# A change to a kernel

A Trainium2 kernel in raw Bass. Each change is traced through the code before it is run; then its result is given, and at the end why.

## The inputs

From the reference program:

~~~python
kernel_name = 'mk_flamingo_gated_d1_seqx_r8_8587a5'
~~~

The reference program's inputs, by name, type and shape:

~~~text
x: float32 [16, 256, 128]
ctx_1024: float32 [16, 1601, 128]
g_xattn: float32 [1]
g_ffn: float32 [1]
L0_xattn_Wk: float32 [128, 128]
L0_xattn_Wv: float32 [128, 128]
L0_xattn_bv: float32 [128]
L0_xattn_Wq: float32 [128, 128]
L0_xattn_bq: float32 [128]
L0_xattn_Wo: float32 [128, 128]
L0_xattn_bo: float32 [128]
L0_ffn_router_w: float32 [8, 128]
L0_ffn_expert_gate: float32 [8, 128, 256]
L0_ffn_expert_up: float32 [8, 128, 256]
L0_ffn_expert_down: float32 [8, 256, 128]
L0_ffn_shared_gate: float32 [128, 256]
L0_ffn_shared_up: float32 [128, 256]
L0_ffn_shared_down: float32 [256, 128]
~~~

## The kernel

This version passes the check below. Parts that the changes do not touch are left out, as marked.

~~~python
import concourse.bass as bass
from concourse import mybir
from contextlib import ExitStack
F32 = mybir.dt.float32
F32R = mybir.dt.float32r
I32 = mybir.dt.int32
U32 = mybir.dt.uint32
ALU = mybir.AluOpType
ACT = mybir.ActivationFunctionType
AX = mybir.AxisListType
def flamingo_layer(nc, x, ctx_t, ctx_n, ctx_tail, gates, wq, wk, wv, wo_t, bq, bv, bo,
                   router_t, expert_gu, expert_down, shared_gu, shared_down, out):
    B, D, NK = ctx_t.shape
    T = x.shape[1] // 128
    NT = B * T
    E = router_t.shape[1]
    FF = expert_down.shape[1]
    FC = FF // 128
    BANK = 512
    KC = -(-NK // 128)
    KF = NK // 128
    KR = NK - KF * 128
    SB = -(-NK // BANK)
    NKP = NK + NK % 2
    HALF = 2 * BANK
    SCALE = float(D) ** -0.5
    EPS = 1e-5
    REGION = NT + 1
    NJ = NT + E - 1
    SPARE = NJ - NT
    ROWS = (E * REGION + SPARE) * 128
    SLOTS = -(-NJ // 4) * 4
    EARLY = 8
    DEPTH = 4
    assert D == 128 and T == 2 and SB == 4 and KC - KF == 1 and B % 2 == 0 and FC == 2 and EARLY % 2 == 0
    sorted_x = nc.dram_tensor("sorted_x", (ROWS, D), F32).ap()
    sorted_y = nc.dram_tensor("sorted_y", (NJ * 128, D), F32).ap()
    ctx = ExitStack()
    with ctx:
        def sb(name, shape, dt=F32):
            return ctx.enter_context(nc.sbuf_tensor(name, shape, dt))
        def pb(name, shape, dt=F32):
            return ctx.enter_context(nc.psum_tensor(name, shape, dt))
        X = sb("X", [128, B, T, D])
# ... lines 45 to 67 left out
        ones = sb("ones", [128, 128])
        zeros = sb("zeros", [128, 128])
        before = sb("before", [128, 128])
        powers = sb("powers", [128, 2, T])
# ... lines 72 to 88 left out
        region_f = sb("region_f", [128, T, E])
        top = sb("top", [128, 2, T])
# ... lines 91 to 93 left out
        seen = sb("seen", [128, T, E])
        place = sb("place", [128, T, E])
# ... lines 96 to 99 left out
        shift = sb("shift", [128, E])
        row_shift = sb("row_shift", [128, NT])
        row_of = sb("row_of", [128, NT], U32)
        e_top = sb("e_top", [128, T])
        score = sb("score", [128, T])
        xs = [sb(f"xs{i}", [128, T, D]) for i in range(2)]
        count_f = sb("count_f", [128, E])
# ... lines 107 to 131 left out
        ps_place = ps_q[:, 256:256 + T * E].rearrange("p (t e) -> p t e", e=E)
        ps_logit = ps_q[:, 256 + T * E:256 + 2 * T * E].rearrange("p (t e) -> p t e", e=E)
        ps_count = ps_q[:, 256 + 2 * T * E:256 + 2 * T * E + E]
# ... lines 135 to 148 left out
        S = {n: ctx.enter_context(nc.semaphore(n)) for n in names}
        def ring(name, n):
            return [ctx.enter_context(nc.semaphore(f"{name}{i}")) for i in range(n)]
        ctx_t_in = ring("ctx_t_in", 2)
        ctx_n_in = ring("ctx_n_in", 2)
        scattered = ring("scattered", 2)
# ... lines 155 to 157 left out
        block = ctx.enter_context(nc.Block())
        def wait(eng, name, count):
            if type(count) is int and count <= 0:
                return
            eng.wait_ge(S[name] if type(name) is str else name, count)
        def settle(eng):
            eng.sem_inc(S["settled"], 1)
        def over_batches(eng, step):
            def alone(b):
                step(b, b // 2, b % 2, lambda k: 0 <= b + k < B)
            for b in range(5):
                alone(b)
            with eng.Fori(2, B // 2 - 1) as i:
                step(2 * i + 1, i, 1, lambda k: True)
                step(2 * i + 2, i + 1, 0, lambda k: True)
            for b in range(B - 1, B + 3):
                alone(b)
        SEGMENTS = [(0, EARLY, 0, False), (EARLY, NJ, 0, True), (EARLY + NJ, NT - EARLY, EARLY, False)]
        def over_items(eng, count, step):
            def alone(m):
                step(m, m // DEPTH, m % DEPTH, lambda k: 0 <= m + k < count)
            looped = max(0, (count - 1) // DEPTH - 2)
            for m in range(2 * DEPTH):
                alone(m)
            if looped:
                with eng.Fori(2, 2 + looped) as i:
                    for k in range(DEPTH):
                        step(DEPTH * i + k, i, k, lambda n: True)
            for m in range(DEPTH * (2 + looped), count + 2):
                alone(m)
# ... lines 188 to 265 left out
        def _(pool):
# ... lines 267 to 292 left out
            def low_part(b, par):
                wait(pool, "ctx_hi_ready", b + 1)
                pool.tensor_tensor(ctx_lo[par][:, 0:NK], ctx_raw[par][:, 0:NK], ctx_hi[par][:, 0:NK].bitcast(F32),
                                   ALU.subtract).then_inc(S["ctx_lo_ready"], 1)
            def add_bias(b):
                wait(pool, "xn_ready", b + 1)
                settle(pool)
                pool.tensor_tensor(X[:, b, :, :], X[:, b, :, :],
                                   b_vo[:, :].rearrange("p (o d) -> p o d", o=1).to_broadcast([128, T, D]),
                                   ALU.add).then_inc(S["x_bias_ready"], 1)
            def scatter(b, half, par):
                wait(pool, "e_top_ready", b + 1)
                settle(pool)
                pool.tensor_scalar(e_top[:, :], e_top[:, :], 1.0, None, ALU.add).then_inc(S["score_part"], 1)
                wait(pool, "score_part", b + 1)
                pool.tensor_tensor(score[:, :], e_top[:, :], powers[:, 1, :], ALU.pow).then_inc(S["score_ready"], 1)
                wait(pool, "score_ready", b + 1)
                wait(pool, scattered[par], 16 * T * half)
                pool.tensor_tensor(xs[par][:, :, :], xn2[par][:, :, :],
                                   score[:, :].rearrange("p (t o) -> p t o", o=1).to_broadcast([128, T, D]),
# ... lines 313 to 319 left out
            def step(b, half, par, has):
                if has(-2):
                    reciprocal_std2(b - 2, par)
                if has(1):
                    reciprocal_std(b + 1, 1 - par)
                    low_part(b + 1, 1 - par)
                    add_bias(b + 1)
                if has(-3):
                    scatter(b - 3, half + (par - 3) // 2, 1 - par)
            reciprocal_std(0, 0)
            low_part(0, 0)
            pool.wait_ge(S["fold_ready"], 4)
            add_bias(0)
            over_batches(pool, step)
            pool.wait_ge(S["rows_final"], 1)
            for k in range(DEPTH):
                pool.wait_ge(y_sorted_out[k], 16 * len(range(k, NJ, DEPTH)))
# ... lines 337 to 341 left out
        def _(act):
# ... lines 343 to 348 left out
            def keep_xn_t(b):
                wait(act, "xt_done", b + 1)
                wait(act, "query_done", b)
                act.activation(xn_t[:, :], ps_q[:, 0:T * 128], ACT.Copy).then_inc(S["xt_ready"], 1)
            def query_high(b, par):
                wait(act, "query_done", b + 1)
                wait(act, "scores_done", 2 * SB * (b - 1))
                act.activation(q_hi[par][:, :], ps_q[:, T * 128:], ACT.Identity, bias=c_qk[:, 0:1]).then_inc(S["q_hi_ready"], 1)
# ... lines 357 to 363 left out
            def keep_turned(b, par, t, g):
                if t == 0:
                    wait(act, "pv_done", b - 1)
                wait(act, "turned_done", 4 * (T * b + t) + g + 1)
                act.activation(probs_t[par][:, 4 * g:4 * g + 4, t, :],
                               ps_t[0][:, :].rearrange("p (c q) -> p c q", c=4), ACT.Copy).then_inc(S["pt_act"], 1)
# ... lines 370 to 373 left out
            def keep_xn2_t(b):
                wait(act, "xn2_turned", b + 1)
                wait(act, "logits_done", b)
                act.activation(xn2_new[:, :], ps_q[:, 0:T * 128], ACT.Copy).then_inc(S["xn2_new_ready"], 1)
                act.activation(xn2_t[:, bass.ds(T * b, T), :], ps_q[:, 0:T * 128].rearrange("p (t q) -> p t q", t=T),
                               ACT.Copy).then_inc(S["xn2_t_ready"], 1)
            def exp_top(b, par):
                wait(act, "top_ready", b + 1)
                wait(act, "score_ready", b)
                act.activation(e_top[:, :], top[:, par, :], ACT.Exp, scale=-1.0).then_inc(S["e_top_ready"], 1)
            def step(b, half, par, has):
                if has(-1):
                    keep_turned(b - 1, 1 - par, 1, 0)
                    keep_turned(b - 1, 1 - par, 1, 2)
                if has(0):
                    exponentials(b, par, 0)
                if has(-3):
                    exp_top(b - 3, 1 - par)
                if has(1):
                    high_part(b + 1, half + (par + 1) // 2, 1 - par)
                if has(-2):
                    keep_xn2_t(b - 2)
                if has(0):
                    keep_turned(b, par, 0, 0)
                    keep_turned(b, par, 0, 2)
                if has(1):
                    keep_xn_t(b + 1)
                if has(0):
                    exponentials(b, par, 1)
                if has(1):
                    query_high(b + 1, 1 - par)
                if has(-1):
                    keep_o(b - 1)
            act.wait_ge(S["pad_ready"], 5)
            high_part(0, 0, 0)
            keep_xn_t(0)
            act.wait_ge(S["fold_ready"], 2)
            query_high(0, 0)
            over_batches(act, step)
            for base, count, _, _ in SEGMENTS:
                def item(m, group, k, has):
                    j = k % 2
                    if has(0):
                        wait(act, "gu_done", base + m + 1)
                        act.activation(silu[j][:, :], ps_gu[j][:, 0:FF], ACT.Silu).then_inc(S["silu_ready"], 1)
                    if has(-1):
                        wait(act, "hid_turned", base + m)
                        act.activation(hid_t[1 - j][:, :, :], ps_ht[1 - j][:, 0:FF].rearrange("p (c q) -> p c q", c=FC),
                                       ACT.Copy).then_inc(S["hid_t_ready"], 1)
                over_items(act, count, item)
        @block.vector
        def _(dve):
            for i in range(2):
                dve.memset(ctx_hi[i][:, NK:NKP].bitcast(F32), 0.0).then_inc(S["pad_ready"], 1)
                dve.memset(ctx_lo[i][:, NK:NKP].bitcast(F32), 0.0).then_inc(S["pad_ready"], 1)
            dve.memset(seen[:, :, :], 0.0).then_inc(S["pad_ready"], 1)
            def statistics(b, par):
                wait(dve, "stats_ready", b)
                settle(dve)
                for t in range(T):
                    last = dve.bn_stats(stats[:, t, :], X[:, b, t, :])
                last.then_inc(S["stats_part"], 1)
                wait(dve, "stats_part", b + 1)
                wait(dve, "xn_ready", b - 1)
                settle(dve)
                for t in range(T):
                    last = dve.bn_aggr(mv[:, par, t, :], stats[:, t, :])
                last.then_inc(S["stats_ready"], 1)
            def normalize(b, par):
                wait(dve, "rstd_ready", b + 1)
                wait(dve, "xt_done", b)
                for t in range(T):
                    last = dve.tensor_scalar(xn[:, t, :], X[:, b, t, :], mv[:, par, t, 0:1], rstd[:, par, t:t + 1],
                                             ALU.subtract, ALU.mult)
                last.then_inc(S["xn_ready"], 1)
            def part_max(b, t, k):
                tile = T * b + t
                lo, hi = ((0, HALF), (HALF, NK))[k]
                wait(dve, "scores_done", SB * tile + 2 * k + 2)
                dve.tensor_reduce(mx[:, t, k:k + 1], ps_s[:, lo:hi], AX.X, ALU.max, negate=True).then_inc(S["max_part"], 1)
                if k == 1:
                    wait(dve, "max_part", 2 * tile + 2)
                    dve.tensor_tensor(neg_max[:, t:t + 1], mx[:, t, 0:1], mx[:, t, 1:2], ALU.min).then_inc(S["neg_max_ready"], 1)
            def keep_turned(b, par, t, g):
                if t == 0:
                    wait(dve, "pv_done", b - 1)
                wait(dve, "turned_done", 4 * (T * b + t) + g + 1)
                if g == 1:
                    dve.tensor_copy(probs_t[par][:, 4:8, t, :], ps_t[1][:, :].rearrange("p (c q) -> p c q", c=4)).then_inc(S["pt_dve"], 1)
                else:
                    dve.tensor_copy(probs_t[par][0:KR, KF, t, :], ps_t[1][0:KR, 0:128]).then_inc(S["pt_dve"], 1)
            def query_low(b, par):
                wait(dve, "q_hi_ready", b + 1)
                dve.scalar_tensor_tensor(out=q_lo[par][:, :], in0=ps_q[:, T * 128:], scalar=c_qk[:, 0:1],
                                         in1=q_hi[par][:, :].bitcast(F32), op0=ALU.add, op1=ALU.subtract).then_inc(S["q_lo_ready"], 1)
            def result(b, par):
                wait(dve, "exp_done", 2 * T * b + 2 * T)
                wait(dve, "x2_ready", b)
                dve.tensor_tensor(den_sum[:, :], den[:, par, :, 0], den[:, par, :, 1], ALU.add).then_inc(S["den_part"], 1)
                wait(dve, "den_part", b + 1)
                dve.reciprocal(den_inv[:, :], den_sum[:, :]).then_inc(S["den_ready"], 1)
                wait(dve, "den_ready", b + 1)
                wait(dve, "proj_done", b + 1)
                wait(dve, "x_bias_ready", b + 1)
                for t in range(T):
                    last = dve.scalar_tensor_tensor(out=X[:, b, t, :], in0=ps_o[:, (T + t) * 128:(T + t + 1) * 128],
                                                    scalar=den_inv[:, t:t + 1], in1=X[:, b, t, :], op0=ALU.mult, op1=ALU.add)
                last.then_inc(S["x2_ready"], 1)
            def statistics2(b, par):
                wait(dve, "x2_ready", b + 1)
                wait(dve, "stats2_ready", b)
                settle(dve)
                for t in range(T):
                    last = dve.bn_stats(stats2[:, t, :], X[:, b, t, :])
                last.then_inc(S["stats2_part"], 1)
                wait(dve, "stats2_part", b + 1)
                wait(dve, "xn2_ready", b - 1)
                settle(dve)
                for t in range(T):
                    last = dve.bn_aggr(mv2[:, par, t, :], stats2[:, t, :])
                last.then_inc(S["stats2_ready"], 1)
# ... lines 495 to 502 left out
            def bcast(v):
                return v.rearrange("p (t o) -> p t o", o=1).to_broadcast([128, T, E])
            def find_top(b, par):
                wait(dve, "logits_done", b + 1)
                wait(dve, "e_top_ready", b - 1)
                dve.tensor_reduce(top[:, par, :], ps_logit, AX.X, ALU.max).then_inc(S["top_ready"], 1)
                wait(dve, "top_ready", b + 1)
                wait(dve, "route_step", 3 * b)
                dve.tensor_tensor(tie[:, :, :], ps_logit, bcast(top[:, par, :]), ALU.is_equal).then_inc(S["route_step"], 1)
            def choose(b, par):
                wait(dve, "route_step", 3 * b + 1)
                dve.tensor_tensor(tie[:, :, :], tie[:, :, :], rank_f[:, :, :], ALU.mult).then_inc(S["route_step"], 1)
                wait(dve, "route_step", 3 * b + 2)
                dve.tensor_reduce(first[:, :], tie[:, :, :], AX.X, ALU.max).then_inc(S["route_step"], 1)
                wait(dve, "route_step", 3 * b + 3)
                dve.tensor_tensor(onehot[:, par, :, :], tie[:, :, :], bcast(first[:, :]), ALU.is_equal).then_inc(S["onehot_ready"], 1)
                wait(dve, "onehot_ready", b + 1)
                wait(dve, "seen_step", b)
                dve.tensor_tensor(seen[:, 1, :], seen[:, 0, :], onehot[:, par, 0, :], ALU.add).then_inc(S["seen_ready"], 1)
            def find_place(b, par):
                wait(dve, "places_done", b + 1)
                wait(dve, "xn2_t_ready", b + 2 if type(b) is not int else min(b + 2, B))
                dve.tensor_tensor(place[:, :, :], ps_place, region_f[:, :, :], ALU.add).then_inc(S["place_step"], 1)
                wait(dve, "place_step", 3 * b + 1)
                dve.tensor_tensor(place[:, :, :], place[:, :, :], onehot[:, par, :, :], ALU.mult).then_inc(S["place_step"], 1)
                wait(dve, "place_step", 3 * b + 2)
                dve.tensor_reduce(row_f[:, :], place[:, :, :], AX.X, ALU.add).then_inc(S["place_step"], 1)
                wait(dve, "place_step", 3 * b + 3)
                wait(dve, scattered[par], 16 * T * b_half(b))
                dve.tensor_copy(row_new[par][:, :], row_f[:, :]).then_inc(S["row_ready"], 1)
                dve.tensor_tensor(seen[:, 0, :], seen[:, 1, :], onehot[:, par, 1, :], ALU.add).then_inc(S["seen_step"], 1)
                wait(dve, "row_ready", b + 1)
                settle(dve)
                dve.tensor_copy(onehots[:, bass.ds(T * b, T), :], onehot[:, par, :, :]).then_inc(S["kept_rows"], 1)
                dve.tensor_copy(rows[:, bass.ds(T * b, T)], row_f[:, :]).then_inc(S["kept_rows"], 1)
            halves = {}
            def b_half(b):
                return halves["place"]
            def step(b, half, par, has):
                halves["place"] = half + (par - 3) // 2
                if has(0):
                    part_max(b, 0, 0)
                if has(-1):
                    keep_turned(b - 1, 1 - par, 1, 1)
                if has(0):
                    part_max(b, 0, 1)
                if has(-1):
                    keep_turned(b - 1, 1 - par, 1, 3)
                if has(-2):
                    normalize2(b - 2, par)
                if has(1):
                    statistics(b + 1, 1 - par)
                    normalize(b + 1, 1 - par)
                if has(0):
                    part_max(b, 1, 0)
                    keep_turned(b, par, 0, 1)
                if has(-3):
                    find_place(b - 3, 1 - par)
                if has(-2):
                    find_top(b - 2, par)
                if has(0):
                    part_max(b, 1, 1)
                    keep_turned(b, par, 0, 3)
                if has(-2):
                    choose(b - 2, par)
                if has(1):
                    query_low(b + 1, 1 - par)
                if has(-1):
                    result(b - 1, 1 - par)
                    statistics2(b - 1, 1 - par)
            dve.wait_ge(S["ld_x"], 16)
            statistics(0, 0)
            normalize(0, 0)
            dve.wait_ge(S["ld_w"], 16 * 9)
            dve.tensor_copy(b_v_cols[:, :], b_v[:, 0:1].to_broadcast([128, 128])).then_inc(S["bias_cols"], 1)
            dve.wait_ge(S["fold_done"], 1)
            dve.tensor_scalar(m_qk[:, :], ps_o[:, 0:128], SCALE, None, ALU.mult).then_inc(S["fold_ready"], 1)
            dve.tensor_scalar(c_qk[:, :], ps_o[:, 384:385], SCALE, None, ALU.mult).then_inc(S["fold_ready"], 1)
            dve.wait_ge(S["gates_ready"], 1)
# ... lines 582 to 587 left out
            dve.tensor_copy(rank_f[:, :, :], rank_i[:, :, :]).then_inc(S["rank_ready"], 1)
            dve.tensor_copy(region_f[:, :, :], region_i[:, :, :]).then_inc(S["rank_ready"], 1)
            dve.tensor_copy(slot_f[:, :, :], slot_i[:, :, :]).then_inc(S["rank_ready"], 1)
            dve.wait_ge(S["rank_ready"], 3)
            dve.wait_ge(S["ld_x_rest"], 16)
            over_batches(dve, step)
            steps = [0]
            def table(op):
                wait(dve, "table_step", steps[0])
                op().then_inc(S["table_step"], 1)
                steps[0] += 1
            def by_slot(v):
                return v.to_broadcast([128, SLOTS, E])
            def by_expert(v):
                return v.rearrange("p (o e) -> p o e", o=1).to_broadcast([128, SLOTS, E])
            def slots(v):
                return v.rearrange("p (j o) -> p j o", o=1)
            def tables():
                dve.wait_ge(S["counted"], 1)
                dve.tensor_copy(count_i[:, :], ps_count).then_inc(S["table_ready"], 1)
                table(lambda: dve.tensor_copy(count_f[:, :], ps_count))
                table(lambda: dve.scalar_tensor_tensor(out=past[:, :, :], in0=by_slot(slot_f[:, :, :]), scalar=128.0,
                                                       in1=by_expert(count_f[:, :]), op0=ALU.mult, op1=ALU.is_lt))
                table(lambda: dve.tensor_reduce(tiles[:, :], past[:, :, :].rearrange("p j e -> p e j"), AX.X, ALU.add))
                table(lambda: dve.tensor_copy(tiles_end[:, 0:1], tiles[:, 0:1]))
                for e in range(1, E):
                    table(lambda: dve.tensor_tensor(tiles_end[:, e:e + 1], tiles_end[:, e - 1:e], tiles[:, e:e + 1], ALU.add))
                table(lambda: dve.tensor_tensor(past[:, :, :], by_slot(slot_f[:, :, :]), by_expert(tiles_end[:, :]), ALU.is_ge))
                table(lambda: dve.tensor_reduce(slot_expert[:, :], past[:, :, :], AX.X, ALU.add))
                table(lambda: dve.tensor_tensor(past[:, :, :], past[:, :, :], by_expert(tiles[:, :]), ALU.mult))
                table(lambda: dve.tensor_reduce(slot_base[:, :], past[:, :, :], AX.X, ALU.add))
                table(lambda: dve.scalar_tensor_tensor(out=slot_tile[:, :], in0=slot_expert[:, :], scalar=float(REGION),
                                                       in1=slot_base[:, :], op0=ALU.mult, op1=ALU.subtract))
                table(lambda: dve.tensor_tensor(slot_tile[:, :], slot_tile[:, :], slot_f[:, :, :].rearrange("p j o -> p (j o)"), ALU.add))
                table(lambda: dve.tensor_scalar(slot_expert[:, :], slot_expert[:, :], float(E - 1), None, ALU.min))
                dve.wait_ge(S["table_step"], steps[0])
                dve.tensor_copy(slot_tile_i[:, :], slot_tile[:, :]).then_inc(S["table_ready"], 1)
                dve.tensor_copy(slot_weight_i[:, :], slot_expert[:, :]).then_inc(S["table_ready"], 1)
            def result_rows():
                dve.wait_ge(S["kept_rows"], 2 * B)
                table(lambda: dve.tensor_tensor(shift[:, :], tiles_end[:, :], tiles[:, :], ALU.subtract))
                table(lambda: dve.scalar_tensor_tensor(out=shift[:, :], in0=shift[:, :], scalar=128.0, in1=region_f[:, 0, :],
                                                       op0=ALU.mult, op1=ALU.subtract))
                table(lambda: dve.tensor_tensor(onehots[:, :, :], onehots[:, :, :],
                                                shift[:, :].rearrange("p (o e) -> p o e", o=1).to_broadcast([128, NT, E]), ALU.mult))
                table(lambda: dve.tensor_reduce(row_shift[:, :], onehots[:, :, :], AX.X, ALU.add))
                table(lambda: dve.tensor_tensor(rows[:, :], rows[:, :], row_shift[:, :], ALU.add))
                dve.wait_ge(S["table_step"], steps[0])
                dve.tensor_copy(row_of[:, :], rows[:, :]).then_inc(S["rows_final"], 1)
            x_tiles = X[:, :, :, :].rearrange("p b t d -> p (b t) d")
            def stage_shared(n, tile, j, used):
                wait(dve, "gu_done", used)
                settle(dve)
                dve.tensor_copy(x_stage[j][:, :], xn2_t[:, tile, :]).then_inc(S["x_staged"], 1)
            def stage_sorted(m, j, used):
                wait(dve, "gu_done", used)
                wait(dve, "xs_turned", m + 1)
                dve.tensor_copy(x_stage[j][:, :], ps_x[j][:, 0:128]).then_inc(S["x_staged"], 1)
            def add_experts(n, par, pair):
                wait(dve, gathered[par], 16 * (pair + 1))
                wait(dve, "y_kept", NJ + n + 1)
                settle(dve)
                dve.scalar_tensor_tensor(out=x_tiles[:, n, :], in0=y_token[:, n, :], scalar=g_tanh[:, 1:2],
                                         in1=x_tiles[:, n, :], op0=ALU.mult, op1=ALU.add).then_inc(S["out_ready"], 1)
            def feed_forward(base, count, tile0, experts, finish):
                def item(m, group, k, has):
                    j = k % 2
                    if has(1):
                        if experts:
                            stage_sorted(m + 1, 1 - j, base + m)
                        else:
                            stage_shared(base + m + 1, tile0 + m + 1, 1 - j, base + m)
                    if has(0):
                        wait(dve, "silu_ready", base + m + 1)
                        dve.tensor_tensor(hid[j][:, :], ps_gu[j][:, FF:2 * FF], silu[j][:, :], ALU.mult).then_inc(S["hid_ready"], 1)
                    if has(-2):
                        wait(dve, "down_done", base + m - 1)
                        if experts:
                            wait(dve, y_sorted_out[(k - 2) % DEPTH], 16 * (group + (k - 2) // DEPTH))
                            dve.tensor_copy(y_sorted[(k - 2) % DEPTH][:, :], ps_y[j][:, 0:D]).then_inc(S["y_kept"], 1)
                        else:
                            settle(dve)
                            dve.scalar_tensor_tensor(out=x_tiles[:, tile0 + m - 2, :], in0=ps_y[j][:, 0:D], scalar=g_tanh[:, 1:2],
                                                     in1=x_tiles[:, tile0 + m - 2, :], op0=ALU.mult,
                                                     op1=ALU.add).then_inc(S["y_kept"], 1)
                    if finish and has(-2 * DEPTH):
                        add_experts(m - 2 * DEPTH, j, 2 * group - DEPTH + k // 2)
                if experts:
                    stage_sorted(0, 0, base)
                else:
                    stage_shared(base, tile0, 0, base)
                over_items(dve, count, item)
            feed_forward(*SEGMENTS[0], False)
            tables()
            feed_forward(*SEGMENTS[1], False)
            result_rows()
            feed_forward(*SEGMENTS[2], True)
            for n in range(NT - EARLY - 2 * DEPTH + 2, NT):
                add_experts(n, n % 2, n // 2)
        @block.tensor
        def _(pe):
# ... lines 689 to 694 left out
            def turn_x(b):
                wait(pe, "xn_ready", b + 1)
                wait(pe, "q_lo_ready", b)
                wait(pe, "route_step", 3 * (b - 3) + 1)
                for t in range(T):
                    last = pe.transpose(ps_q[:, t * 128:(t + 1) * 128], xn[:, t, :], ident[:, :])
                last.then_inc(S["xt_done"], 1)
            def query(b):
                wait(pe, "xt_ready", b + 1)
                pe.matmul(ps_q[:, T * 128:], m_qk[:, :], xn_t[:, :], start=True, stop=True).then_inc(S["query_done"], 1)
# ... lines 705 to 717 left out
            def turn_probs(b, t, g):
                tile = T * b + t
                if g % 2 == 0:
                    wait(pe, "exp_done", 2 * tile + g // 2 + 1)
                wait(pe, "pt_act" if g % 2 == 0 else "pt_dve", 2 * tile + g // 2)
                for c in range(4 * g, min(4 * g + 4, KC)):
                    n = min(128, NK - c * 128)
                    last = pe.transpose(ps_t[g % 2][0:n, (c % 4) * 128:(c % 4 + 1) * 128],
                                        probs[t][:, c * 128:c * 128 + n], ident[:, :])
                last.then_inc(S["turned_done"], 1)
            def weigh(b, half, par, chunks):
                tile = T * b + 1
                for c in chunks:
                    if c == 0:
                        wait(pe, ctx_n_in[par], 32 * half + 32)
                        wait(pe, "x2_ready", b)
                    if c % 4 == 0:
                        wait(pe, "pt_act" if c % 8 == 0 else "pt_dve", 2 * tile + c // 8 + 1)
                    n = min(128, NK - c * 128)
                    last = pe.matmul(ps_o[:, 0:T * 128], ctx_rows[par][0:n, c, :],
                                     probs_t[par][0:n, c, :, :].rearrange("p t q -> p (t q)"), start=(c == 0), stop=(c == KC - 1))
                if chunks[-1] == KC - 1:
                    last.then_inc(S["pv_done"], 1)
            def project(b):
                wait(pe, "o_ready", b + 1)
                for t in range(T):
                    last = pe.matmul(ps_o[:, (T + t) * 128:(T + t + 1) * 128], o_t[:, t * 128:(t + 1) * 128], w_vo[:, :],
                                     start=True, stop=True)
                last.then_inc(S["proj_done"], 1)
            def flat(v):
                return v.rearrange("p t e -> p (t e)")
            def places(b, par):
                wait(pe, "seen_ready", b + 1)
                pe.matmul(flat(ps_place), ones[:, :], flat(seen[:, :, :]), start=True, stop=False)
                pe.matmul(flat(ps_place), before[:, :], flat(onehot[:, par, :, :]), start=False, stop=True).then_inc(S["places_done"], 1)
            def turn_xn2(b, par):
                wait(pe, "xn2_ready", b + 1)
                for t in range(T):
                    last = pe.transpose(ps_q[:, t * 128:(t + 1) * 128], xn2[par][:, t, :], ident[:, :])
                last.then_inc(S["xn2_turned"], 1)
            def logits(b):
                wait(pe, "xn2_new_ready", b + 1)
                wait(pe, "xn2_t_ready", b + 1)
                wait(pe, "place_step", 3 * (b - 1) + 1)
                for t in range(T):
                    last = pe.matmul(ps_logit[:, t, :], xn2_new[:, t * 128:(t + 1) * 128], w_router[:, :], start=True, stop=True)
                last.then_inc(S["logits_done"], 1)
            def step(b, half, par, has):
                earlier = half + (par - 1) // 2
                for k in range(SB):
                    if has(0):
                        scores(b, par, 0, k)
                    if has(-1):
                        turn_probs(b - 1, 1, k)
                if has(-1):
                    weigh(b - 1, earlier, 1 - par, range(0, 7))
                if has(-3):
                    places(b - 3, 1 - par)
                if has(-2):
                    turn_xn2(b - 2, par)
                for k in range(SB):
                    if has(0):
                        scores(b, par, 1, k)
                        turn_probs(b, 0, k)
                    if k == 1 and has(-2):
                        logits(b - 2)
                if has(1):
                    turn_x(b + 1)
                if has(-1):
                    weigh(b - 1, earlier, 1 - par, range(7, 10))
                if has(1):
                    query(b + 1)
                if has(-1):
                    weigh(b - 1, earlier, 1 - par, range(10, KC))
                    project(b - 1)
            pe.wait_ge(S["matrix_ready"], 3)
            turn_x(0)
            pe.wait_ge(S["fold_ready"], 4)
            query(0)
            over_batches(pe, step)
            pe.wait_ge(S["seen_step"], B)
            pe.matmul(ps_count, ones[:, :], seen[:, 0, :], start=True, stop=True).then_inc(S["counted"], 1)
            pe.wait_ge(S["ld_ffn"], 16 * (3 + E))
            def turn_sorted(base, m, k, group):
                wait(pe, x_sorted_in[k], 16 * group + 16)
                wait(pe, "x_staged", base + m - 1)
                pe.transpose(ps_x[k % 2][:, 0:128], x_sorted[k][:, :], ident[:, :]).then_inc(S["xs_turned"], 1)
            expert_of = {n: pe.alloc_register(f"expert_of{n}") for n in range(-2, DEPTH)}
            for n in range(DEPTH):
                pe.reg_mov(expert_of[n], 0)
            for base, count, _, experts in SEGMENTS:
                def weights(k):
                    return pe.snap(expert_of[k], min_val=0, max_val=E - 1) if experts else E
                def item(m, group, k, has):
                    j = k % 2
                    if experts and has(1):
                        turn_sorted(base, m + 1, (k + 1) % DEPTH, group + (k + 1) // DEPTH)
                    if experts and k == 0:
                        for n in (-2, -1):
                            pe.reg_mov(expert_of[n], expert_of[n + DEPTH])
                        if has(0):
                            pe.load([expert_of[n] for n in range(DEPTH)], slot_weight_i[0:1, bass.ds(m, DEPTH)])
                    if has(0):
                        e = weights(k)
                        wait(pe, "x_staged", base + m + 1)
                        wait(pe, "hid_ready", base + m - 1)
                        if experts:
                            settle(pe)
                        pe.matmul(ps_gu[j], x_stage[j][:, :], w_gu[:, bass.ds(e * 2 * FF, 2 * FF)],
                                  start=True, stop=True).then_inc(S["gu_done"], 1)
                    if has(-1):
                        wait(pe, "hid_ready", base + m)
                        for c in range(FC):
                            last = pe.transpose(ps_ht[1 - j][:, c * 128:(c + 1) * 128], hid[1 - j][:, c * 128:(c + 1) * 128], ident[:, :])
                        last.then_inc(S["hid_turned"], 1)
                    if has(-2):
                        e = weights(k - 2)
                        wait(pe, "hid_t_ready", base + m - 1)
                        wait(pe, "y_kept", base + m - 3 if type(m) is not int or m > 2 else base)
                        if experts:
                            settle(pe)
                        for c in range(FC):
                            last = pe.matmul(ps_y[j][:, 0:D], hid_t[j][:, c, :], w_down[:, bass.ds((e * FC + c) * D, D)],
                                             start=(c == 0), stop=(c == FC - 1))
                        last.then_inc(S["down_done"], 1)
                if experts:
                    pe.wait_ge(S["table_ready"], 3)
                    turn_sorted(base, 0, 0, 0)
                over_items(pe, count, item)
def kernel(**inputs):
    import numpy as np
# ... lines 849 to 852 left out
    B, NK, D = ctx.shape
# ... lines 854 to 870 left out
    args = [nc.dram_tensor(k, v.shape, mybir.dt.from_np(v.dtype), kind="ExternalInput").ap() for k, v in arrays.items()]
    out = nc.dram_tensor("out", g["x"].shape, F32, kind="ExternalOutput").ap()
# ... lines 873 to 875 left out
~~~

## The check

Each version is built for the chip and then run in the instruction-level simulator with its race detector on. The run must end, and the outputs must be finite and agree with the reference within bounds. A version can fail by a data race, a semaphore race, a deadlock, NaN or inf, wrong values, a read of memory that it has not written, or a refusal by the build. The simulator fills memory that was never written with NaN and refuses most reads of bytes that still belong to an earlier tile. The race detector takes semaphore waits and drains, with what follows from them, as order. Queue order serves between TensorE's matmuls and transposes, except in the row-tile case below; on another engine it does not order a compute instruction's write after an earlier compute instruction's read, whatever the distance. It also counts as data races, when nothing orders them, two engines on one PSUM bank and 32-partition quadrant, reads included; two matmuls from different row tiles of one tiling mode into one bank and quadrant; and two Pool instructions in which different Q7 cores both read or both write the same 16 partitions, the cores being counted from each operand's start partition. A wait on an engine's compute instruction covers its earlier compute instructions. Most reads of SBUF or PSUM bytes last written under another tensor's name are refused, padding included.

## Change 1, to the kernel above

~~~diff
--- before.py
+++ after.py
@@ -30,7 +30,7 @@
     SPARE = NJ - NT
     ROWS = (E * REGION + SPARE) * 128
     SLOTS = -(-NJ // 4) * 4
-    EARLY = 8
+    EARLY = 14
     DEPTH = 4
     assert D == 128 and T == 2 and SB == 4 and KC - KF == 1 and B % 2 == 0 and FC == 2 and EARLY % 2 == 0
     sorted_x = nc.dram_tensor("sorted_x", (ROWS, D), F32).ap()
@@ -100,7 +100,7 @@
         shift = sb("shift", [128, E])
         row_shift = sb("row_shift", [128, NT])
         row_of = sb("row_of", [128, NT], U32)
-        e_top = sb("e_top", [128, T])
+        e_top = sb("e_top", [128, 2, T])
         score = sb("score", [128, T])
         xs = [sb(f"xs{i}", [128, T, D]) for i in range(2)]
         count_f = sb("count_f", [128, E])
@@ -162,7 +162,7 @@
             eng.wait_ge(S[name] if type(name) is str else name, count)
         def settle(eng):
             eng.sem_inc(S["settled"], 1)
-        def over_batches(eng, step):
+        def over_batches(eng, step, behind):
             def alone(b):
                 step(b, b // 2, b % 2, lambda k: 0 <= b + k < B)
             for b in range(5):
@@ -170,7 +170,7 @@
             with eng.Fori(2, B // 2 - 1) as i:
                 step(2 * i + 1, i, 1, lambda k: True)
                 step(2 * i + 2, i + 1, 0, lambda k: True)
-            for b in range(B - 1, B + 3):
+            for b in range(B - 1, B + behind):
                 alone(b)
         SEGMENTS = [(0, EARLY, 0, False), (EARLY, NJ, 0, True), (EARLY + NJ, NT - EARLY, EARLY, False)]
         def over_items(eng, count, step):
@@ -303,9 +303,9 @@
             def scatter(b, half, par):
                 wait(pool, "e_top_ready", b + 1)
                 settle(pool)
-                pool.tensor_scalar(e_top[:, :], e_top[:, :], 1.0, None, ALU.add).then_inc(S["score_part"], 1)
+                pool.tensor_scalar(e_top[:, par, :], e_top[:, par, :], 1.0, None, ALU.add).then_inc(S["score_part"], 1)
                 wait(pool, "score_part", b + 1)
-                pool.tensor_tensor(score[:, :], e_top[:, :], powers[:, 1, :], ALU.pow).then_inc(S["score_ready"], 1)
+                pool.tensor_tensor(score[:, :], e_top[:, par, :], powers[:, 1, :], ALU.pow).then_inc(S["score_ready"], 1)
                 wait(pool, "score_ready", b + 1)
                 wait(pool, scattered[par], 16 * T * half)
                 pool.tensor_tensor(xs[par][:, :, :], xn2[par][:, :, :],
@@ -330,7 +330,7 @@
             low_part(0, 0)
             pool.wait_ge(S["fold_ready"], 4)
             add_bias(0)
-            over_batches(pool, step)
+            over_batches(pool, step, 3)
             pool.wait_ge(S["rows_final"], 1)
             for k in range(DEPTH):
                 pool.wait_ge(y_sorted_out[k], 16 * len(range(k, NJ, DEPTH)))
@@ -379,8 +379,8 @@
                                ACT.Copy).then_inc(S["xn2_t_ready"], 1)
             def exp_top(b, par):
                 wait(act, "top_ready", b + 1)
-                wait(act, "score_ready", b)
-                act.activation(e_top[:, :], top[:, par, :], ACT.Exp, scale=-1.0).then_inc(S["e_top_ready"], 1)
+                wait(act, "score_ready", b - 1)
+                act.activation(e_top[:, par, :], top[:, par, :], ACT.Exp, scale=-1.0).then_inc(S["e_top_ready"], 1)
             def step(b, half, par, has):
                 if has(-1):
                     keep_turned(b - 1, 1 - par, 1, 0)
@@ -409,7 +409,13 @@
             keep_xn_t(0)
             act.wait_ge(S["fold_ready"], 2)
             query_high(0, 0)
-            over_batches(act, step)
+            over_batches(act, step, 1)
+            def finish(m):
+                if m == 4:
+                    keep_xn2_t(B - 1)
+                elif m == 6:
+                    exp_top(B - 2, 0)
+                    exp_top(B - 1, 1)
             for base, count, _, _ in SEGMENTS:
                 def item(m, group, k, has):
                     j = k % 2
@@ -420,6 +426,8 @@
                         wait(act, "hid_turned", base + m)
                         act.activation(hid_t[1 - j][:, :, :], ps_ht[1 - j][:, 0:FF].rearrange("p (c q) -> p c q", c=FC),
                                        ACT.Copy).then_inc(S["hid_t_ready"], 1)
+                    if base == 0:
+                        finish(m)
                 over_items(act, count, item)
         @block.vector
         def _(dve):
@@ -519,10 +527,11 @@
                 wait(dve, "onehot_ready", b + 1)
                 wait(dve, "seen_step", b)
                 dve.tensor_tensor(seen[:, 1, :], seen[:, 0, :], onehot[:, par, 0, :], ALU.add).then_inc(S["seen_ready"], 1)
+            def add_region(b):
+                wait(dve, "places_done", b + 1)
+                wait(dve, "xn2_t_ready", b + 2 if type(b) is not int or b < B - 2 else b + 1)
+                dve.tensor_tensor(place[:, :, :], ps_place, region_f[:, :, :], ALU.add).then_inc(S["place_step"], 1)
             def find_place(b, par):
-                wait(dve, "places_done", b + 1)
-                wait(dve, "xn2_t_ready", b + 2 if type(b) is not int else min(b + 2, B))
-                dve.tensor_tensor(place[:, :, :], ps_place, region_f[:, :, :], ALU.add).then_inc(S["place_step"], 1)
                 wait(dve, "place_step", 3 * b + 1)
                 dve.tensor_tensor(place[:, :, :], place[:, :, :], onehot[:, par, :, :], ALU.mult).then_inc(S["place_step"], 1)
                 wait(dve, "place_step", 3 * b + 2)
@@ -540,8 +549,12 @@
                 return halves["place"]
             def step(b, half, par, has):
                 halves["place"] = half + (par - 3) // 2
+                if has(-2):
+                    result(b - 2, par)
                 if has(0):
                     part_max(b, 0, 0)
+                if has(-2):
+                    statistics2(b - 2, par)
                 if has(-1):
                     keep_turned(b - 1, 1 - par, 1, 1)
                 if has(0):
@@ -553,6 +566,8 @@
                 if has(1):
                     statistics(b + 1, 1 - par)
                     normalize(b + 1, 1 - par)
+                if has(-3):
+                    add_region(b - 3)
                 if has(0):
                     part_max(b, 1, 0)
                     keep_turned(b, par, 0, 1)
@@ -567,9 +582,6 @@
                     choose(b - 2, par)
                 if has(1):
                     query_low(b + 1, 1 - par)
-                if has(-1):
-                    result(b - 1, 1 - par)
-                    statistics2(b - 1, 1 - par)
             dve.wait_ge(S["ld_x"], 16)
             statistics(0, 0)
             normalize(0, 0)
@@ -590,7 +602,7 @@
             dve.tensor_copy(slot_f[:, :, :], slot_i[:, :, :]).then_inc(S["rank_ready"], 1)
             dve.wait_ge(S["rank_ready"], 3)
             dve.wait_ge(S["ld_x_rest"], 16)
-            over_batches(dve, step)
+            over_batches(dve, step, 1)
             steps = [0]
             def table(op):
                 wait(dve, "table_step", steps[0])
@@ -602,18 +614,21 @@
                 return v.rearrange("p (o e) -> p o e", o=1).to_broadcast([128, SLOTS, E])
             def slots(v):
                 return v.rearrange("p (j o) -> p j o", o=1)
-            def tables():
+            def count_tiles():
                 dve.wait_ge(S["counted"], 1)
                 dve.tensor_copy(count_i[:, :], ps_count).then_inc(S["table_ready"], 1)
                 table(lambda: dve.tensor_copy(count_f[:, :], ps_count))
                 table(lambda: dve.scalar_tensor_tensor(out=past[:, :, :], in0=by_slot(slot_f[:, :, :]), scalar=128.0,
                                                        in1=by_expert(count_f[:, :]), op0=ALU.mult, op1=ALU.is_lt))
                 table(lambda: dve.tensor_reduce(tiles[:, :], past[:, :, :].rearrange("p j e -> p e j"), AX.X, ALU.add))
+            def sum_tiles():
                 table(lambda: dve.tensor_copy(tiles_end[:, 0:1], tiles[:, 0:1]))
                 for e in range(1, E):
                     table(lambda: dve.tensor_tensor(tiles_end[:, e:e + 1], tiles_end[:, e - 1:e], tiles[:, e:e + 1], ALU.add))
+            def find_experts():
                 table(lambda: dve.tensor_tensor(past[:, :, :], by_slot(slot_f[:, :, :]), by_expert(tiles_end[:, :]), ALU.is_ge))
                 table(lambda: dve.tensor_reduce(slot_expert[:, :], past[:, :, :], AX.X, ALU.add))
+            def find_tiles():
                 table(lambda: dve.tensor_tensor(past[:, :, :], past[:, :, :], by_expert(tiles[:, :]), ALU.mult))
                 table(lambda: dve.tensor_reduce(slot_base[:, :], past[:, :, :], AX.X, ALU.add))
                 table(lambda: dve.scalar_tensor_tensor(out=slot_tile[:, :], in0=slot_expert[:, :], scalar=float(REGION),
@@ -623,17 +638,45 @@
                 dve.wait_ge(S["table_step"], steps[0])
                 dve.tensor_copy(slot_tile_i[:, :], slot_tile[:, :]).then_inc(S["table_ready"], 1)
                 dve.tensor_copy(slot_weight_i[:, :], slot_expert[:, :]).then_inc(S["table_ready"], 1)
-            def result_rows():
+            def shift_rows():
                 dve.wait_ge(S["kept_rows"], 2 * B)
                 table(lambda: dve.tensor_tensor(shift[:, :], tiles_end[:, :], tiles[:, :], ALU.subtract))
                 table(lambda: dve.scalar_tensor_tensor(out=shift[:, :], in0=shift[:, :], scalar=128.0, in1=region_f[:, 0, :],
                                                        op0=ALU.mult, op1=ALU.subtract))
                 table(lambda: dve.tensor_tensor(onehots[:, :, :], onehots[:, :, :],
                                                 shift[:, :].rearrange("p (o e) -> p o e", o=1).to_broadcast([128, NT, E]), ALU.mult))
+            def find_rows():
                 table(lambda: dve.tensor_reduce(row_shift[:, :], onehots[:, :, :], AX.X, ALU.add))
                 table(lambda: dve.tensor_tensor(rows[:, :], rows[:, :], row_shift[:, :], ALU.add))
                 dve.wait_ge(S["table_step"], steps[0])
                 dve.tensor_copy(row_of[:, :], rows[:, :]).then_inc(S["rows_final"], 1)
+            def finish(m):
+                if m == 1:
+                    result(B - 1, 1)
+                    statistics2(B - 1, 1)
+                elif m == 2:
+                    add_region(B - 2)
+                    find_place(B - 2, 0)
+                elif m == 3:
+                    normalize2(B - 1, 1)
+                elif m == 5:
+                    find_top(B - 1, 1)
+                    choose(B - 1, 1)
+                elif m == 7:
+                    add_region(B - 1)
+                    find_place(B - 1, 1)
+                elif m == 9:
+                    count_tiles()
+                elif m == 10:
+                    sum_tiles()
+                elif m == 11:
+                    find_experts()
+                elif m == 12:
+                    find_tiles()
+                elif m == 14:
+                    shift_rows()
+                elif m == 15:
+                    find_rows()
             x_tiles = X[:, :, :, :].rearrange("p b t d -> p (b t) d")
             def stage_shared(n, tile, j, used):
                 wait(dve, "gu_done", used)
@@ -649,17 +692,17 @@
                 settle(dve)
                 dve.scalar_tensor_tensor(out=x_tiles[:, n, :], in0=y_token[:, n, :], scalar=g_tanh[:, 1:2],
                                          in1=x_tiles[:, n, :], op0=ALU.mult, op1=ALU.add).then_inc(S["out_ready"], 1)
-            def feed_forward(base, count, tile0, experts, finish):
+            def feed_forward(base, count, tile0, experts, adds):
                 def item(m, group, k, has):
                     j = k % 2
-                    if has(1):
-                        if experts:
-                            stage_sorted(m + 1, 1 - j, base + m)
-                        else:
-                            stage_shared(base + m + 1, tile0 + m + 1, 1 - j, base + m)
                     if has(0):
                         wait(dve, "silu_ready", base + m + 1)
                         dve.tensor_tensor(hid[j][:, :], ps_gu[j][:, FF:2 * FF], silu[j][:, :], ALU.mult).then_inc(S["hid_ready"], 1)
+                    if has(2):
+                        if experts:
+                            stage_sorted(m + 2, j, base + m + 1)
+                        else:
+                            stage_shared(base + m + 2, tile0 + m + 2, j, base + m + 1)
                     if has(-2):
                         wait(dve, "down_done", base + m - 1)
                         if experts:
@@ -670,17 +713,18 @@
                             dve.scalar_tensor_tensor(out=x_tiles[:, tile0 + m - 2, :], in0=ps_y[j][:, 0:D], scalar=g_tanh[:, 1:2],
                                                      in1=x_tiles[:, tile0 + m - 2, :], op0=ALU.mult,
                                                      op1=ALU.add).then_inc(S["y_kept"], 1)
-                    if finish and has(-2 * DEPTH):
+                    if base == 0:
+                        finish(m)
+                    if adds and has(-2 * DEPTH):
                         add_experts(m - 2 * DEPTH, j, 2 * group - DEPTH + k // 2)
-                if experts:
-                    stage_sorted(0, 0, base)
-                else:
-                    stage_shared(base, tile0, 0, base)
+                for m in range(2):
+                    if experts:
+                        stage_sorted(m, m, base)
+                    else:
+                        stage_shared(base + m, tile0 + m, m, base)
                 over_items(dve, count, item)
             feed_forward(*SEGMENTS[0], False)
-            tables()
             feed_forward(*SEGMENTS[1], False)
-            result_rows()
             feed_forward(*SEGMENTS[2], True)
             for n in range(NT - EARLY - 2 * DEPTH + 2, NT):
                 add_experts(n, n % 2, n // 2)
@@ -767,6 +811,8 @@
                 for k in range(SB):
                     if has(0):
                         scores(b, par, 0, k)
+                    if k == 0 and has(-2):
+                        project(b - 2)
                     if has(-1):
                         turn_probs(b - 1, 1, k)
                 if has(-1):
@@ -781,22 +827,33 @@
                         turn_probs(b, 0, k)
                     if k == 1 and has(-2):
                         logits(b - 2)
+                if has(-1):
+                    weigh(b - 1, earlier, 1 - par, range(7, 10))
                 if has(1):
                     turn_x(b + 1)
                 if has(-1):
-                    weigh(b - 1, earlier, 1 - par, range(7, 10))
+                    weigh(b - 1, earlier, 1 - par, range(10, KC))
                 if has(1):
                     query(b + 1)
-                if has(-1):
-                    weigh(b - 1, earlier, 1 - par, range(10, KC))
-                    project(b - 1)
             pe.wait_ge(S["matrix_ready"], 3)
             turn_x(0)
             pe.wait_ge(S["fold_ready"], 4)
             query(0)
-            over_batches(pe, step)
-            pe.wait_ge(S["seen_step"], B)
-            pe.matmul(ps_count, ones[:, :], seen[:, 0, :], start=True, stop=True).then_inc(S["counted"], 1)
+            over_batches(pe, step, 1)
+            def finish(m):
+                if m == 0:
+                    project(B - 1)
+                elif m == 1:
+                    places(B - 2, 0)
+                elif m == 3:
+                    turn_xn2(B - 1, 1)
+                elif m == 4:
+                    logits(B - 1)
+                elif m == 6:
+                    places(B - 1, 1)
+                elif m == 8:
+                    pe.wait_ge(S["seen_step"], B)
+                    pe.matmul(ps_count, ones[:, :], seen[:, 0, :], start=True, stop=True).then_inc(S["counted"], 1)
             pe.wait_ge(S["ld_ffn"], 16 * (3 + E))
             def turn_sorted(base, m, k, group):
                 wait(pe, x_sorted_in[k], 16 * group + 16)
@@ -810,8 +867,6 @@
                     return pe.snap(expert_of[k], min_val=0, max_val=E - 1) if experts else E
                 def item(m, group, k, has):
                     j = k % 2
-                    if experts and has(1):
-                        turn_sorted(base, m + 1, (k + 1) % DEPTH, group + (k + 1) // DEPTH)
                     if experts and k == 0:
                         for n in (-2, -1):
                             pe.reg_mov(expert_of[n], expert_of[n + DEPTH])
@@ -830,6 +885,8 @@
                         for c in range(FC):
                             last = pe.transpose(ps_ht[1 - j][:, c * 128:(c + 1) * 128], hid[1 - j][:, c * 128:(c + 1) * 128], ident[:, :])
                         last.then_inc(S["hid_turned"], 1)
+                    if experts and has(2):
+                        turn_sorted(base, m + 2, (k + 2) % DEPTH, group + (k + 2) // DEPTH)
                     if has(-2):
                         e = weights(k - 2)
                         wait(pe, "hid_t_ready", base + m - 1)
@@ -840,9 +897,12 @@
                             last = pe.matmul(ps_y[j][:, 0:D], hid_t[j][:, c, :], w_down[:, bass.ds((e * FC + c) * D, D)],
                                              start=(c == 0), stop=(c == FC - 1))
                         last.then_inc(S["down_done"], 1)
+                    if base == 0:
+                        finish(m)
                 if experts:
                     pe.wait_ge(S["table_ready"], 3)
-                    turn_sorted(base, 0, 0, 0)
+                    for m in range(2):
+                        turn_sorted(base, m, m, 0)
                 over_items(pe, count, item)
 def kernel(**inputs):
     import numpy as np
~~~

### Trace

1. The diff in order.
- EARLY goes 8 to 14, which resizes SEGMENTS.
- `e_top` becomes [128, 2, T]; `scatter` and `exp_top` index it by par, and the `score_ready` wait drops from b to b - 1.
- `over_batches` takes `behind`: pool 3, the others 1.
- ACT, DVE and PE get `finish(m)`, called from items with base == 0.
- `add_region` is split out of `find_place` and moved earlier.
- `result` and `statistics2` move from has(-1) at the end of a step to has(-2) near its start. `project` moves the same way on PE, and `weigh` is reordered.
- The table code is cut into pieces. Staging and `turn_sorted` run two items ahead.

2. Which batch work is left for `finish`? The last step is now b = B, par 0. On DVE it runs result(B-2), statistics2(B-2), keep_turned for B-1, normalize2(B-2), add_region(B-3), find_place(B-3), find_top(B-2) and choose(B-2). Remaining are result, statistics2, normalize2, find_top and choose for B-1, and add_region and find_place for B-2 and B-1. The branches m = 1, 2, 3, 5, 7 name all of them. On ACT, exp_top(B-2), exp_top(B-1) and keep_xn2_t(B-1) are named. On PE, project(B-1), places(B-2), places(B-1), turn_xn2(B-1) and logits(B-1) are named. The coverage by name is complete.

3. `e_top` slots: exp_top(b) writes slot par, last read by the pow of scatter(b-2). `wait(act, "score_ready", b - 1)` covers scatter 0..b-2. find_top(b) overwrites `top[par]`, read by exp_top(b-2), and waits `e_top_ready` b - 1. For `score`, one Pool chain with `score_ready` waits remains. This closes.

4. `result` one step later: `weigh(b-1)` restarts ps_o at c == 0 with `wait(pe, "x2_ready", b)`, b being the batch weighed. In step b that is x2_ready >= b - 1, so result(b-2) is done. DVE issues result(b-2) first in step b, and PE issues project(b-2) after scores(b,0,0), before turn_probs and weigh. There is no cycle: scores(b,0,0) would need only work of earlier steps, though `scores` is left out. `den[par]` is rewritten by exponentials(b), which need neg_max of b; DVE issues that after result(b-2) with waits between. This closes as far as printed.

5. `add_region(b-3)` in step b waits xn2_t_ready b - 1, meaning keep_xn2_t(b-2). ACT reaches that after exponentials(b,0), which need part_max(b,0,1), already issued ahead of add_region on DVE. logits(b-2) on PE waits place_step 3(b-3)+1, which add_region gives. No cycle. For the tail, add_region(B-2) waits xn2_t_ready B-1, supplied by ACT in step B; add_region(B-1) waits B, supplied by ACT m = 4.

6. First feed-forward trips. DVE stages items 0 and 1 with gu_done 0. At m = 0: silu_ready 1, then stage item 2 into slot 0 after gu_done 1. At m = 1: silu 2, stage 3 after gu_done 2, result(B-1) after proj_done B, which PE gives at its m = 0. At m = 2: down_done 1 comes from PE m = 2 after hid_t_ready 1 from ACT m = 1. PE m = 1 places(B-2) waits seen_ready B-1, given by choose(B-2) in step B. DVE therefore reaches find_place(B-2, 0) at m = 2.

7. Inside `find_place`: `wait(dve, scattered[par], 16 * T * b_half(b))` precedes `tensor_copy(row_new[par]...)`. Does b_half still return the right value outside `step`? It returns `halves["place"]`, set only by `halves["place"] = half + (par - 3) // 2` in `step`. In the old tail, step B+1 (half B/2, par 1) gave B/2 - 1, and step B+2 (half B/2+1, par 0) gave B/2 - 1. Now the last assignment is in step B: B/2 + (-3)//2 = B/2 - 2, correct for batch B-3 only. `finish` assigns nothing.

8. Numbers with T = 2: find_place(B-2, 0) waits scattered[0] >= 32*(B/2-2). Parity 0 batches 0, 2, ..., B-4 are B/2 - 1 scatters, so the wait covers through B-6. The scatter of B-4 used row_new[0] and is not covered. The right count is 32*(B/2-1).

9. Is B-4's scatter ordered with DVE some other way? Pool's `wait(pool, scattered[par], 16 * T * half)` for scatter(B-2) covers B-4, but it stands after `e_top_ready` B-1, and ACT issues exp_top(B-2) only at its m = 6. Even then DVE waits on nothing behind it before m = 2. scatter(B-3) waits only on scattered[1]. Waits by DVE on Pool results (rstd, bias) cover Pool instructions, not the reads of B-4's scatter DMA; the Trainium skill's DMA page gives the full completion count as the only sign that a transfer is finished. The DMA lines of `scatter` and the body of `normalize2` are left out, but the passing code's own wait before this write guards this buffer. The same shortfall occurs at m = 7 for row_new[1] and batch B-3.

10. The item loop: with count = 14, looped = 13//4 - 2 = 1, so m = 8..11 go through `eng.Fori(2, 3)`, perhaps as expressions rather than ints (`type(m) is not int` elsewhere shows the distinction). `finish(m)` tests `m == 8` on PE and `m == 9`, `10`, `11` on DVE. If such a comparison is false, `counted`, count_tiles, sum_tiles and find_experts are never emitted. find_tiles at m = 12 would then read `past` and `tiles` unwritten, and `table_ready` would stop at 2 while PE waits for 3. If the comparison is truthy, PE would emit project(B-1) again. What the comparison yields is builder behaviour not shown. Either way this shows up in execution after m = 2.

11. Sorted staging: turn_sorted(m+2) waits x_staged base + m + 1, the staging of item m, which last read ps_x[m % 2]. stage_sorted(m+2) waits gu_done base+m+1, which frees slot j. The last turns and stagings obey has(2). This closes.

12. Weighing: the stale half count leaves the DVE write of row_new[0] unordered against the scatter DMA of batch B-4, on every schedule, at DVE item 2. The item loop's skipped table work is a second fault, met later as an unwritten read or a hang; it would come first only if the build rejected it. The forecast is a data race on `row_new`.

Verdict before the run: it fails with a data race (chance of passing: 4 in 100).

### Result

The version failed with a data race.

~~~text
RaceCondition: Single-core race (core 0)
WRITE(row_new0) without proper synchronization with prior op READ(row_new0) that updates scattered0 to 208, but this WRITE only waited on scattered0 >= 192.
Prior Instruction I-924 :  PL DMACopy out=[dt.float32@sorted_x_set:[[128, 34688], [1, 128]]] in=[dt.float32@xs0_set:[[256, 128], [1, 128]], dt.uint32@row_new0_set:[[2, 128], [1, 1]], R[Pool_last_index_922]] queue=qPoolDynamic mode=Copy oob_is_err=True cce_op=AluOpType.bypass single_packet=False ant_dge_precooked=False  update:S[scattered0]+=16
Current Instruction I-2625 : DVE TensorCopy wait:S[scattered0]>=192 out=[dt.uint32@row_new0_set:[[2, 128], [1, 2]]] in=[dt.float32@row_f_set:[[2, 128], [1, 2]]]  update:S[row_ready]++1
~~~

## Trying a fix

Steps 7 and 8 found it: `scattered0 >= 192` on the DVE write is the stale count for B = 16; the DMACopy reaching 208 belongs to batch 12. Both tail calls need 224. Step 10's doubt about the untraced `finish` numbers is met too, by unrolling the first segment.

~~~diff
--- before.py
+++ after.py
@@ -177,5 +177,5 @@
             def alone(m):
                 step(m, m // DEPTH, m % DEPTH, lambda k: 0 <= m + k < count)
-            looped = max(0, (count - 1) // DEPTH - 2)
+            looped = max(0, (count - 1) // DEPTH - 2) if count > EARLY else 0
             for m in range(2 * DEPTH):
                 alone(m)
@@ -652,4 +652,5 @@
                 dve.tensor_copy(row_of[:, :], rows[:, :]).then_inc(S["rows_final"], 1)
             def finish(m):
+                halves["place"] = B // 2 - 1
                 if m == 1:
                     result(B - 1, 1)
~~~

Seven scatters per parity, 32 * 7 = 224, now precede each tail write of `row_new`; those scatters need no later DVE item, so no cycle arises. Items 8 to 11 of the 14 are plain ints, so every `finish` branch is emitted once, at the price of more instructions. The main risk is left out: PSUM views of `ps_y` or `ps_x` may share the bank of `ps_o` or `ps_q` with the deferred tail work. Chance of passing: 77 in 100.

The patched version passed the check.

The pass bears out that resetting `halves["place"]` in `finish` cures the race. That the new wait adds no more order than needed follows from the count, not from the pass: 224 is what the seven earlier scatters of each parity give. The patched version was not run on a chip. The unrolling, which gives up the first segment's hardware loop, was not tested alone and may be needless. "at the price of more instructions" is false of the items: the one-trip loop also held items 8 to 11 once. The PSUM risk was a guess at left-out lines.

## Why change 1 failed

The rule that decides the case: a compute instruction's write must be ordered after the completion of every earlier DMA that reads its bytes, by semaphore waits or drains and what follows from them. It comes from the message. Before the change, steps B + 1 and B + 2 of the old tail each set `halves["place"]` to B/2 - 1 before calling `find_place`. The Trainium skill's DMA page says that only the full completion count shows the transfer finished. No chip run was made.

The trace in hindsight. The forecast of a data race on `row_new` was right. Steps 7 and 8 decided it, and they hold. Step 10's "Either way this shows up in execution after m = 2" and step 12's "The item loop's skipped table work is a second fault" state as fact what rests on a guess about how the loop variable compares, which the printed code does not show. No printed run bears them out: the failing run stopped at the race, and the patched version unrolls those items, so its pass cannot show that the loop was at fault. The pass does settle the ordering doubts of steps 4 and 5, where `scores` and `exponentials` are left out. Step 9's second shortfall, at m = 7, is sound, was not run alone, and is repaired too.

To carry over. When a helper that takes its semaphore count from shared state is called from a new place, recompute that count for the new call: here the last `step` left `halves["place"]` one scatter batch short.
